# A change to a kernel

A Trainium2 kernel in raw Bass. Each change is traced through the code before it is run; then its result is given, and at the end why.

## The inputs

The reference program's inputs, by name, type and shape:

~~~text
x: float32 [6250, 64]
src: int32 [206250]
dst: int32 [206250]
edge_attr_64: float32 [206250, 64]
L0_gnn_u: float32 [16, 32]
L0_gnn_W1: float32 [128, 128]
L0_gnn_b1: float32 [128]
L0_gnn_W2: float32 [128, 128]
L0_gnn_b2: float32 [128]
L0_gnn_Wa: float32 [128, 224]
L0_gnn_ba: float32 [128]
L0_gnn_Wb: float32 [64, 128]
L0_gnn_bb: float32 [64]
~~~

## The kernel

This version passes the check below. Lines that stand in the diff are not repeated here, as marked.

~~~python
import concourse.bass as bass
from concourse import mybir
from contextlib import ExitStack
N, E, D, H, DU = 6250, 206250, 64, 128, 32
P = 128
TILE = 128
TPG = 4
# ... lines 8 to 24 stand in the diff
def build(nc, x, src_cols, dst_cols, src_rows, dst_rows, ea, u, w1t, b1, w2t, b2, wat, ba, wbt, bb, out):
    f32, bf16, i32 = mybir.dt.float32, mybir.dt.bfloat16, mybir.dt.int32
    ALU = mybir.AluOpType
    ACT = mybir.ActivationFunctionType
# ... lines 29 to 35 stand in the diff
            return ctx.enter_context(nc.sbuf_tensor(name, shape, dt))
        def sem(name):
            return ctx.enter_context(nc.semaphore(name))
# ... lines 39 to 65 stand in the diff
        L = sb("L", [P, UNROLL, H], f32)
        S = sb("S", [P, 4, TPG, TILE], f32)
        h1 = sb("h1", [P, 2, GE], f32)
        h2 = sb("h2", [P, 2, TPG, C], f32)
        cnt = sb("cnt", [P, UNROLL, TPG], f32)
        extra = sb("extra", [P, 2, TPG], f32)
        idx = sb("idx", [P, UNROLL, TPG], i32)
        gidx = sb("gidx", [P, GRING, TPG], i32)
        zeros = sb("zeros", [P, C * 10], f32)
        ident = sb("ident", [P, P], f32)
        tri = sb("tri", [P, P], f32)
        onesf = sb("onesf", [P, P], f32)
# ... lines 78 to 85 stand in the diff
        waa = sb("waa", [H, H], f32)
        wau = sb("wau", [DU, H], f32)
        wb = sb("wb", [H, D], f32)
        u0 = sb("u0", [DU, 1], f32)
        b1b = sb("b1b", [P, H], f32)
        b2b = sb("b2b", [P, H], f32)
        b2w = sb("b2w", [P, 2, H], f32)
        b2p = sb("b2p", [P, 3, H], bf16)
        b2R = sb("b2R", [P, TPG, H], bf16)
# ... lines 95 to 108 stand in the diff
        bank = ctx.enter_context(nc.psum_tensor("bank", [P, 8, 512], f32))
        psDst, psSrc = bank[:, 0, :], bank[:, 1, :]
        def psL1(s):
            return bank[:, 2 + s, :]
# ... lines 113 to 127 stand in the diff
        ln_squared = sem("ln_squared")
        ln_var = sem("ln_var")
        ln_std = sem("ln_std")
        h_ready = sem("h_ready")
        hT_psum = sem("hT_psum")
        hT_ready = sem("hT_ready")
# ... lines 134 to 146 stand in the diff
        ea_in = [sem(f"ea_in{q}") for q in range(4)]
        win_in = [sem(f"win_in{q}") for q in range(UNROLL)]
        bcast_done = sem("bcast_done")
        oh_ready = sem("oh_ready")
        mask_ready = sem("mask_ready")
        extra_ready = sem("extra_ready")
        idx_ready = sem("idx_ready")
        l1_done = sem("l1_done")
        h1_ready = sem("h1_ready")
        l2_done = sem("l2_done")
        h2_ready = sem("h2_ready")
        sum_done = sem("sum_done")
        scat_ready = sem("scat_ready")
# ... lines 160 to 167 stand in the diff
        z_psum = sem("z_psum")
        z_ready = sem("z_ready")
        o_psum = sem("o_psum")
        o_ready = sem("o_ready")
        stored = sem("stored")
        block = ctx.enter_context(nc.Block())
        def live(i, j):
            return not isinstance(i, int) or 0 <= UNROLL * i + j < NG
        def wait(eng, s, value):
            if not isinstance(value, int) or value > 0:
                eng.wait_ge(s, value)
        def run_steps(eng, step, lead, lag):
            for j in range(-lead, UNROLL):
                step(0, j)
            with eng.Fori(1, STEPS - 1) as i:
                for j in range(UNROLL):
                    step(i, j)
            for j in range(UNROLL + lag):
# ... lines 186 to 209 stand in the diff
                g = UNROLL * i + j
                if j % 2 == 0:
# ... lines 212 to 227 stand in the diff
                sp.dma_start(out_v[:, RCH * c:RCH * (c + 1), :], o_sb[:, RCH * c:RCH * (c + 1), :]).then_inc(stored, 16)
            sp.wait_ge(stored, 16 * NCH)
        @block.gpsimd
        def _(pool):
            nc.gpsimd.memset(ident[:, :], 0.0).then_inc(consts, 1)
            nc.gpsimd.memset(tri[:, :], 1.0).then_inc(consts, 1)
            nc.gpsimd.memset(onesf[:, :], 1.0).then_inc(consts, 1)
            nc.gpsimd.memset(onesb[:, :], 1.0).then_inc(consts, 1)
# ... lines 236 to 252 stand in the diff
            pool.reg_load(nought, zeros[0:1, 0:1].bitcast(i32))
            def step(i, j, general):
                if general and live(i, j + GLEAD):
                    s = (j + GLEAD) % GRING
                    n = UNROLL * i + j + GLEAD
                    wait(pool, gathered[s], 16 * TPG * (UNROLL // GRING * i + (j + GLEAD) // GRING))
                    wait(pool, l1_done, n - GRING + 1)
                    nc.gpsimd.tensor_copy(gidx[:, s, :], dstI[:, ds(TPG * n, TPG)]).then_inc(gidx_ready, 1)
                    pool.wait_ge(gidx_ready, n + 1)
                    pool.reg_add(bound, nought, NROWS - 1)
                    for t in range(TPG):
                        nc.gpsimd.indirect_dma_start(out=X[:, s, t, :], out_offset=None, in_=table,
                                                     in_offset=bass.IndirectOffsetOnAxis(ap=gidx[:, s, t:t + 1], axis=0), bounds_check=bound).then_inc(gathered[s], 16)
                if not live(i, j) or j < 0:
                    return
# ... lines 268 to 281 stand in the diff
            with pool.If(general == 0):
                run_steps(pool, lambda i, j: step(i, j, False), 0, 0)
            with pool.If(general == 1):
# ... lines 285 to 294 stand in the diff
            act.dma_start(wb[:, :], wbt).then_inc(wz_in, 16)
            with nc.allow_non_contiguous_dma("two columns of a float per partition"):
                act.dma_start(u0[:, :], u[0:1, :].rearrange("a k -> k a")).then_inc(wz_in, 16)
# ... lines 298 to 314 stand in the diff
                    act.wait_ge(l1_done, g + 1)
                    wait(act, l2_done, g - 1)
                    nc.scalar.activation(h1[:, j % 2, :], psL1(j % 2), ACT.Relu).then_inc(h1_ready, 1)
                if live(i, j - 1):
                    g = UNROLL * i + j - 1
                    act.wait_ge(l2_done, g + 1)
                    wait(act, sum_done, g - 1)
                    nc.scalar.activation(h2[:, (j - 1) % 2, :, 0:H], psL2((j - 1) % 2).rearrange("p (t f) -> p t f", t=TPG), ACT.Relu).then_inc(h2_ready, 1)
                if live(i, j - 2):
                    g = UNROLL * i + j - 2
                    act.wait_ge(sum_done, g + 1)
                    for t in range(TPG):
                        n = TPG * (j - 2 - 4) + t
                        wait(act, added[n % NSETS], 16 * (UNROLL * TPG // NSETS * i + n // NSETS + 1))
                    nc.scalar.activation(scat[:, (j - 2) % 4, :, :].rearrange("p (a t) c -> p a (t c)", a=2), psSum, ACT.Copy).then_inc(scat_ready, 1)
            run_steps(act, step, 0, 2)
            for c in range(NCH + 2):
                if c < NCH:
                    act.wait_ge(aggT_psum, c + 1)
                    if c >= 2:
                        act.wait_ge(z_psum, c - 1)
                    nc.scalar.activation(aggT[:, c % 2, :], bank[:, c % 2, :], ACT.Copy).then_inc(aggT_ready, 1)
                if 1 <= c <= NCH:
                    act.wait_ge(z_psum, c)
                    if c >= 3:
                        act.wait_ge(o_psum, c - 2)
                    nc.scalar.activation(zT[:, (c - 1) % 2, :], bank[:, 2 + (c - 1) % 2, :], ACT.Relu, bias=biasz[:, :]).then_inc(z_ready, 1)
        @block.vector
        def _(dve):
            V = nc.vector
            count = [0]
            def link(ins):
# ... lines 347 to 395 stand in the diff
            link(V.tensor_tensor(b2w[:, 1, :], b2w[:, 0, :], b2p[:, 1, :], ALU.subtract))
            link(V.tensor_copy(b2p[:, 2, :], b2w[:, 1, :]))
# ... lines 398 to 412 stand in the diff
                                                      in1=tri[:, :], op0=ALU.is_equal, op1=ALU.mult, accum_out=cnt[:, j, t:t + 1])
                    mask.then_inc(mask_ready, 1)
                if live(i, j - 1):
                    g = UNROLL * i + j - 1
                    dve.wait_ge(mask_ready, g + 1)
                    wait(dve, idx_ready, g - 1)
                    V.scalar_tensor_tensor(out=extra[:, (j - 1) % 2, :], in0=cnt[:, (j - 1) % UNROLL, :], scalar=1.5, in1=toscrap[:, ds(TPG * g, TPG)],
                                           op0=ALU.is_gt, op1=ALU.mult).then_inc(extra_ready, 1)
                if live(i, j - 2):
# ... lines 422 to 443 stand in the diff
                    dve.wait_ge(o_psum, n + 1)
                    V.tensor_tensor(o_sb[:, RCH * n:RCH * (n + 1), :], bank[:, 4 + n % 2, 0:RCH * D].rearrange("p (r f) -> p r f", r=RCH),
                                    x_sb[:, RCH * n:RCH * (n + 1), :], ALU.add).then_inc(o_ready, 1)
# ... lines 447 to 457 stand in the diff
                        last = T.transpose(bank[0:D, c % 2, r * P:(r + 1) * P], h_sb[:, RCH * c + r, :], ident[:, :])
                    last.then_inc(hT_psum, 1)
                if c >= 1:
                    n = c - 1
                    pe.wait_ge(hT_ready, n + 1)
                    if n >= 2:
                        pe.wait_ge(p_ready, n - 1)
# ... lines 465 to 476 stand in the diff
            def step(i, j, general):
                if live(i, j) and j >= 0:
                    g = UNROLL * i + j
                    pe.wait_ge(oh_ready, g + 1)
                    pe.wait_ge(ea_in[j // 2], 16 * (i + 1))
                    pe.wait_ge(win_in[j], 16 * (i + 1))
                    wait(pe, h1_ready, g - 1)
                    if not general:
                        T.matmul(psL1(j % 2), L[:, j, :], R[:, j, :], start=True, stop=True).then_inc(l1_done, 1)
                    else:
                        T.matmul(psL1(j % 2), L[:, j, :], R[:, j, :], start=True, stop=False)
                        pe.wait_ge(gathered[j % GRING], 16 * TPG * (UNROLL // GRING * i + j // GRING + 1))
                        for t in range(TPG):
                            last = T.matmul(psL1(j % 2)[:, t * TILE:(t + 1) * TILE], X[:, j % GRING, t, :], ident[:, :], start=False, stop=t == TPG - 1)
                        last.then_inc(l1_done, 1)
                if live(i, j - 1) and j - 1 >= -1:
                    g = UNROLL * i + j - 1
                    s = (j - 1) % 2
                    pe.wait_ge(h1_ready, g + 1)
                    wait(pe, h2_ready, g - 1)
                    T.matmul(psL2(s), onesb[:, :], b2R[:, :, :].rearrange("p t f -> p (t f)"), start=True, stop=False)
                    for t in range(TPG):
                        last = T.matmul(psL2(s)[:, t * H:(t + 1) * H], h1[:, s, t * TILE:(t + 1) * TILE], w2[:, :], start=False, stop=t == TPG - 1)
                    last.then_inc(l2_done, 1)
                if live(i, j - 2):
                    g = UNROLL * i + j - 2
                    pe.wait_ge(h2_ready, g + 1)
                    pe.wait_ge(mask_ready, g + 1)
                    wait(pe, scat_ready, g)
                    for t in range(TPG):
                        last = T.matmul(bank[:, 6 + t // 2, (t % 2) * C:(t % 2 + 1) * C], S[:, (j - 2) % 4, t, :], h2[:, (j - 2) % 2, t, :], start=True, stop=True)
                    last.then_inc(sum_done, 1)
                if live(i, j + 2):
                    g = UNROLL * i + j + 2
                    jj = (j + 2) % UNROLL
                    col = i + (j + 2) // UNROLL
                    one = sel[:, ds(col, 1)].broadcast_to([P, P])
                    wait(pe, oh_ready, g)
                    T.matmul(psDst, one, dstR[:, jj, :], start=True, stop=True)
                    wait(pe, mask_ready, g)
                    T.matmul(psSrc, one, srcR[:, jj, :], start=True, stop=True).then_inc(bcast_done, 1)
            general = pe.value_load(mode[0:1, 0:1], min_val=0, max_val=1)
            with pe.If(general == 0):
                run_steps(pe, lambda i, j: step(i, j, False), 2, 2)
            with pe.If(general == 1):
                run_steps(pe, lambda i, j: step(i, j, True), 2, 2)
            pe.wait_ge(scat_ready, NG)
            for c in range(NCH + 2):
                if c < NCH:
                    pe.wait_ge(agg_ready, c + 1)
                    if c >= 2:
                        pe.wait_ge(aggT_ready, c - 1)
                    for r in range(RCH):
                        last = T.transpose(bank[:, c % 2, r * P:(r + 1) * P], agg[:, c % 2, r, :], ident[:, :])
                    last.then_inc(aggT_psum, 1)
                if 1 <= c <= NCH:
                    n = c - 1
                    pe.wait_ge(aggT_ready, n + 1)
                    if n >= 2:
                        pe.wait_ge(z_ready, n - 1)
                    T.matmul(bank[:, 2 + n % 2, :], wax[:, :], hT[:, n * GE:(n + 1) * GE], start=True, stop=False)
                    T.matmul(bank[:, 2 + n % 2, :], waa[:, :], aggT[:, n % 2, :], start=False, stop=True).then_inc(z_psum, 1)
                if c >= 2:
                    n = c - 2
                    pe.wait_ge(z_ready, n + 1)
                    if n >= 2:
                        pe.wait_ge(o_ready, n - 1)
                    for r in range(RCH):
                        last = T.matmul(bank[:, 4 + n % 2, r * D:(r + 1) * D], zT[:, n % 2, r * P:(r + 1) * P], wb[:, :], start=True, stop=True)
                    last.then_inc(o_psum, 1)
def kernel(x, src, dst, edge_attr_64, L0_gnn_u, L0_gnn_W1, L0_gnn_b1, L0_gnn_W2, L0_gnn_b2, L0_gnn_Wa, L0_gnn_ba, L0_gnn_Wb, L0_gnn_bb):
    import numpy as np
    import concourse.bacc as bacc
    from concourse.bass_utils import run_bass_kernel_spmd
    def pad(a, n, fill):
        a = np.asarray(a)
        return np.concatenate([a, np.full((n - a.shape[0],) + a.shape[1:], fill, a.dtype)])
    rows = SELP * UNROLL * GE
    src_p = pad(src, rows, NROWS - 1)
    dst_p = pad(dst, rows, N - 1)
    arrays = {
        "x": pad(x, NROWS, 0),
        "src_cols": np.ascontiguousarray(src_p[:NT * TILE].reshape(NT, TILE).T),
# ... lines 560 to 566 stand in the diff
        "w2t": np.ascontiguousarray(np.asarray(L0_gnn_W2).T),
        "b2": np.asarray(L0_gnn_b2),
        "wat": np.ascontiguousarray(np.asarray(L0_gnn_Wa).T),
        "ba": np.asarray(L0_gnn_ba),
        "wbt": np.ascontiguousarray(np.asarray(L0_gnn_Wb).T),
        "bb": np.asarray(L0_gnn_bb),
    }
    nc = bacc.Bacc("TRN2", target_bir_lowering=False, num_devices=1)
    args = {}
    for name, a in arrays.items():
        args[name] = nc.dram_tensor(f"in_{name}", a.shape, mybir.dt.from_np(a.dtype), kind="ExternalInput").ap()
    out = nc.dram_tensor("out", (NROWS, D), mybir.dt.float32, kind="ExternalOutput").ap()
    build(nc, out=out, **args)
    r = run_bass_kernel_spmd(nc, [{f"in_{name}": a for name, a in arrays.items()}], core_ids=[0])
    return r.results[0]["out"][:N]
~~~

## The check

Each version is built for the chip and then run in the instruction-level simulator with its race detector on. The run must end, and the outputs must be finite and agree with the reference within bounds. A version can fail by a data race, a semaphore race, a deadlock, NaN or inf, wrong values, a read of memory that it has not written, or a refusal by the build. The simulator fills memory that was never written with NaN and refuses most reads of bytes that still belong to an earlier tile. The race detector takes semaphore waits and drains, with what follows from them, as order. Queue order serves between TensorE's matmuls and transposes, except in the row-tile case below; on another engine it does not order a compute instruction's write after an earlier compute instruction's read, whatever the distance. It also counts as data races, when nothing orders them, two engines on one PSUM bank and 32-partition quadrant, reads included; two matmuls from different row tiles of one tiling mode into one bank and quadrant; and two Pool instructions in which different Q7 cores both read or both write the same 16 partitions, the cores being counted from each operand's start partition. A wait on an engine's compute instruction covers its earlier compute instructions. Most reads of SBUF or PSUM bytes last written under another tensor's name are refused, padding included.

## Change 1, to the kernel above

~~~diff
--- before.py
+++ after.py
@@ -8,17 +8,20 @@
 GE = TILE * TPG
 UNROLL = 8
 STEPS = -(-E // (GE * UNROLL))
-NG = STEPS * UNROLL
+NG = -(-E // GE)
 NT = NG * TPG
+PAIRS = -(-NG // 2)
 WIN = 64
 SELP = 64
 RB = -(-N // (P * 4)) * 4
 NROWS = P * RB
 RCH = 4
 NCH = RB // RCH
+HALVES = [(0, 7), (7, NCH)]
 C = H + 1
 SCRAP = N
 GRING, GLEAD = 4, 3
+NACC = 4
 NSETS = 4
 EPS = 1e-5
 assert STEPS <= SELP and N + P < NROWS and N + WIN <= NROWS
@@ -29,7 +32,7 @@
     AX = mybir.AxisListType
     ds = bass.ds
     table = nc.dram_tensor("p_table", (NROWS, H), f32, kind="Internal").ap()
-    sums = [nc.dram_tensor(f"sums{k}", (NROWS, C), f32, kind="Internal").ap() for k in range(NSETS)]
+    sums = nc.dram_tensor("sums", (NSETS * NROWS, C), f32, kind="Internal").ap()
     ctx = ExitStack()
     with ctx:
         def sb(name, shape, dt):
@@ -39,27 +42,29 @@
         x_sb = sb("x_sb", [P, RB, D], f32)
         h_sb = sb("h_sb", [P, RB, D], f32)
         o_sb = h_sb
-        hT = sb("hT", [D, NROWS], f32)
-        regA = sb("regA", [P, max(RB * H, 4 * 2 * GE + 4 * TPG * C + GRING * TPG * H)], f32)
-        sq = regA[:, 0:RB * D].rearrange("p (r f) -> p r f", f=D)
-        p_sb = regA[:, 0:RB * H].rearrange("p (r f) -> p r f", f=H)
+        hT_all = sb("hT", [P, NROWS], f32)
+        hT = hT_all[0:D, :]
+        sq = hT_all[:, NROWS - RB * D:NROWS].rearrange("p (r f) -> p r f", f=D)
+        RW = UNROLL * GE
+        KC = RCH * C
+        regA = sb("regA", [P, max(2 * RW, 4 * 2 * GE + 4 * TPG * C + GRING * TPG * H)], f32)
+        src_ri = regA[:, 0:RW].bitcast(i32).rearrange("p (b e) -> p b e", e=GE)
+        src_rf = regA[:, 0:RW].rearrange("p (b e) -> p b e", e=GE)
+        dst_ri = regA[0:SELP, RW:2 * RW].bitcast(i32).rearrange("p (b e) -> p b e", e=GE)
         R = regA[:, 0:4 * 2 * GE].rearrange("p (q e) -> p q e", q=UNROLL)
         o1 = 4 * 2 * GE
         scat = regA[:, o1:o1 + 4 * TPG * C].rearrange("p (s t c) -> p s t c", s=4, c=C)
         o2 = o1 + 4 * TPG * C
         X = regA[:, o2:o2 + GRING * TPG * H].rearrange("p (s t f) -> p s t f", s=GRING, f=H)
-        RW = UNROLL * GE
-        KC = RCH * C
-        regB = sb("regB", [P, max(2 * RW, 2 * NSETS * KC)], f32)
-        src_ri = regB[:, 0:RW].bitcast(i32).rearrange("p (b e) -> p b e", e=GE)
-        dst_rf = regB[:, RW:2 * RW].rearrange("p (b e) -> p b e", e=GE)
-        dst_ri = dst_rf.bitcast(i32)
-        SA = regB[:, 0:2 * NSETS * KC].rearrange("p (s k c) -> p s k c", s=2, k=NSETS)
+        regB = sb("regB", [P, max(RB * H, NACC * NSETS * KC)], f32)
+        p_sb = regB[:, 0:RB * H].rearrange("p (r f) -> p r f", f=H)
+        SA = regB[:, 0:NACC * NSETS * KC].rearrange("p (s k c) -> p s k c", s=NACC, k=NSETS)
         srcR = sb("srcR", [P, UNROLL, GE], bf16)
         dstR = sb("dstR", [P, UNROLL, GE], bf16)
-        dst0 = sb("dst0", [SELP, UNROLL], f32)
+        far = hT_all[0:SELP, 0:RW // 2].bitcast(bf16)
         srcI = sb("srcI", [P, NT], i32)
         srcF = sb("srcF", [P, NT], f32)
+        home = sb("home", [P, NT], f32)
         toscrap = sb("toscrap", [P, NT], f32)
         dstI = sb("dstI", [P, NT], i32)
         base = sb("base", [1, SELP * UNROLL], i32)
@@ -78,8 +83,11 @@
         onesb = sb("onesb", [P, P], bf16)
         sel = sb("sel", [P, SELP], bf16)
         winrow = sb("winrow", [P, 1], f32)
+        oh_row = sb("oh_row", [P, 1], f32)
         scrapc = sb("scrapc", [P, 1], f32)
         epsc = sb("epsc", [P, 1], f32)
+        midc = sb("midc", [P, 2], f32)
+        tabrow = sb("tabrow", [P, TPG], f32)
         w1x = sb("w1x", [D, H], f32)
         w2 = sb("w2", [H, H], f32)
         wax = sb("wax", [D, H], f32)
@@ -95,14 +103,14 @@
         bac = sb("bac", [H, 1], f32)
         biasz = sb("biasz", [H, 1], f32)
         bbb = sb("bbb", [P, D], f32)
-        stat = sb("stat", [P, 4, RB], f32)
+        stat = sb("stat", [P, 5, RB], f32)
         viol = sb("viol", [P, 6], f32)
         mode = sb("mode", [1, 1], i32)
         rc = sb("rc", [P, 2, RCH], f32)
         def take(width, at=[0]):
             at[0] += width
             return regA[:, at[0] - width:at[0]]
-        s4, s2, s1 = take(4 * KC), take(2 * KC), take(KC)
+        s2, s1 = take(2 * KC), take(KC)
         agg = take(2 * GE).rearrange("p (s r f) -> p s r f", s=2, f=H)
         aggT = take(2 * GE).rearrange("p (s e) -> p s e", s=2)
         zT = take(2 * GE).rearrange("p (s e) -> p s e", s=2)
@@ -113,15 +121,19 @@
         def psL2(s):
             return bank[:, 4 + s, :]
         psSum = bank[:, 6:8, 0:2 * C]
-        x_in = sem("x_in")
-        rows_in = sem("rows_in")
-        cols_in = sem("cols_in")
+        x_in = [sem(f"x_in{n}") for n in range(2)]
+        src_rows_in = sem("src_rows_in")
+        dst_rows_in = sem("dst_rows_in")
+        src_cols_in = sem("src_cols_in")
+        dst_cols_in = sem("dst_cols_in")
         base_in = sem("base_in")
-        w_in = sem("w_in")
+        w1_in = sem("w1_in")
+        w2_in = sem("w2_in")
+        b2_in = sem("b2_in")
         wz_in = sem("wz_in")
         consts = sem("consts")
         zeroed = sem("zeroed")
-        sums_zeroed = [sem(f"sums_zeroed{k}") for k in range(NSETS)]
+        sums_zeroed = sem("sums_zeroed")
         dve_step = sem("dve_step")
         act_step = sem("act_step")
         ln_centred = sem("ln_centred")
@@ -134,13 +146,17 @@
         p_psum = sem("p_psum")
         p_ready = sem("p_ready")
         table_stored = sem("table_stored")
-        viol_ready = sem("viol_ready")
+        far_ready = sem("far_ready")
         viol_sum = sem("viol_sum")
         mode_ready = sem("mode_ready")
-        src_masked = sem("src_masked")
+        src_high = sem("src_high")
         srcR_ready = sem("srcR_ready")
-        tables_ready = sem("tables_ready")
-        x_used = sem("x_used")
+        dstR_ready = sem("dstR_ready")
+        srcF_ready = sem("srcF_ready")
+        toscrap_ready = sem("toscrap_ready")
+        home_ready = sem("home_ready")
+        sel_ready = sem("sel_ready")
+        b2_ready = sem("b2_ready")
         xbb_ready = sem("xbb_ready")
         zb_psum = sem("zb_psum")
         biasz_ready = sem("biasz_ready")
@@ -160,8 +176,8 @@
         added = [sem(f"added{k}") for k in range(NSETS)]
         gidx_ready = sem("gidx_ready")
         gathered = [sem(f"gathered{s}") for s in range(GRING)]
-        acc_in = [sem(f"acc_in{s}") for s in range(2)]
-        s4_done = sem("s4_done")
+        acc_in = [sem(f"acc_in{s}") for s in range(NACC)]
+        s2_done = sem("s2_done")
         agg_ready = sem("agg_ready")
         aggT_psum = sem("aggT_psum")
         aggT_ready = sem("aggT_ready")
@@ -186,24 +202,26 @@
                 step(STEPS - 1, j)
         @block.sync
         def _(sp):
-            sp.dma_start(x_sb[:, :, :], x.rearrange("(p r) f -> p r f", p=P)).then_inc(x_in, 16)
-            sp.dma_start(dst_ri[0:SELP, :, :], dst_rows).then_inc(rows_in, 16)
-            sp.dma_start(src_ri[0:SELP, :, :], src_rows).then_inc(rows_in, 16)
-            sp.dma_start(src_ri[SELP:P, :, :], src_rows).then_inc(rows_in, 16)
-            sp.dma_start(w1x[:, :], w1t[0:D, :]).then_inc(w_in, 16)
-            sp.dma_start(b1b[:, :], b1.partition_broadcast(P)).then_inc(w_in, 16)
-            sp.dma_start(b2b[:, :], b2.partition_broadcast(P)).then_inc(w_in, 16)
-            sp.dma_start(w2[:, :], w2t).then_inc(w_in, 16)
-            sp.dma_start(L[0:D, :, :], w1t[D:2 * D, :].unsqueeze(1).broadcast_to([D, UNROLL, H])).then_inc(w_in, 16)
-            sp.dma_start(srcI[:, :], src_cols).then_inc(cols_in, 16)
-            sp.dma_start(dstI[:, :], dst_cols).then_inc(cols_in, 16)
+            x_v = x.rearrange("(p r) f -> p r f", p=P)
+            for n, (c0, c1) in enumerate(HALVES):
+                sp.dma_start(x_sb[:, RCH * c0:RCH * c1, :], x_v[:, RCH * c0:RCH * c1, :]).then_inc(x_in[n], 16)
+            sp.dma_start(dst_ri, dst_rows).then_inc(dst_rows_in, 16)
+            sp.dma_start(src_ri[0:SELP, :, :], src_rows).then_inc(src_rows_in, 16)
+            sp.dma_start(src_ri[SELP:P, :, :], src_rows).then_inc(src_rows_in, 16)
+            sp.dma_start(w1x[:, :], w1t[0:D, :]).then_inc(w1_in, 16)
+            sp.dma_start(b1b[:, :], b1.partition_broadcast(P)).then_inc(w1_in, 16)
+            sp.dma_start(L[0:D, :, :], w1t[D:2 * D, :].unsqueeze(1).broadcast_to([D, UNROLL, H])).then_inc(w2_in, 16)
+            sp.dma_start(w2[:, :], w2t).then_inc(w2_in, 16)
             with nc.allow_non_contiguous_dma("first dst of each group"):
                 sp.dma_start(base[0:1, :], dst_rows[:, :, 0:1].rearrange("(a s) b o -> a (s b o)", a=1)).then_inc(base_in, 16)
-            sp.wait_ge(p_ready, NCH)
-            sp.dma_start(table.rearrange("(p r) f -> p r f", p=P), p_sb).then_inc(table_stored, 16)
-            sp.wait_ge(table_stored, 16)
+            table_v = table.rearrange("(p r) f -> p r f", p=P)
+            for c0, c1 in HALVES:
+                sp.wait_ge(p_ready, c1)
+                sp.dma_start(table_v[:, RCH * c0:RCH * c1, :], p_sb[:, RCH * c0:RCH * c1, :]).then_inc(table_stored, 16)
+            sp.wait_ge(srcR_ready, 1)
+            sp.wait_ge(dstR_ready, 1)
             sp.wait_ge(base_in, 16)
-            sp.wait_ge(w_in, 16 * 5)
+            sp.wait_ge(w2_in, 32)
             def step(i, j):
                 if not live(i, j):
                     return
@@ -212,16 +230,16 @@
                     wait(sp, l1_done, g - UNROLL + 2)
                     sp.dma_start(R[0:D, j:j + 2, :], ea[ds(4 * i + j // 2, 1)].rearrange("o f (q e) -> (o f) q e", q=2)).then_inc(ea_in[j // 2], 16)
                 wait(sp, l1_done, g - UNROLL + 1)
+                wait(sp, table_stored, 32)
                 row = sp.value_load(base[0:1, ds(g, 1)], min_val=0, max_val=N - 1)
                 sp.dma_start(L[D:P, j, :], table[ds(row, WIN), :]).then_inc(win_in[j], 16)
             run_steps(sp, step, 0, 0)
             for k in range(NSETS):
-                sp.wait_ge(added[k], 16 * STEPS * UNROLL * TPG // NSETS)
+                sp.wait_ge(added[k], 16 * -(-(NT - k) // NSETS))
+            sums_v = sums.rearrange("(k p r) c -> p k (r c)", k=NSETS, p=P)
             for c in range(NCH):
-                if c >= 2:
-                    sp.wait_ge(s4_done, c - 1)
-                for k in range(NSETS):
-                    sp.dma_start(SA[:, c % 2, k, :], sums[k].rearrange("(p r) c -> p (r c)", p=P)[:, c * KC:(c + 1) * KC]).then_inc(acc_in[c % 2], 16)
+                wait(sp, s2_done, c - NACC + 1)
+                sp.dma_start(SA[:, c % NACC, :, :], sums_v[:, :, c * KC:(c + 1) * KC]).then_inc(acc_in[c % NACC], 16)
             out_v = out.rearrange("(p r) f -> p r f", p=P)
             for c in range(NCH):
                 sp.wait_ge(o_ready, c + 1)
@@ -236,17 +254,26 @@
             nc.gpsimd.memset(h2[:, :, :, H:C], 1.0).then_inc(consts, 1)
             nc.gpsimd.iota(winrow[:, :], [[0, 1]], base=-D, channel_multiplier=1, allow_small_or_imprecise_dtypes=True).then_inc(consts, 1)
             nc.gpsimd.iota(scrapc[:, :], [[0, 1]], base=SCRAP, channel_multiplier=1, allow_small_or_imprecise_dtypes=True).then_inc(consts, 1)
-            pool.wait_ge(consts, 7)
+            nc.gpsimd.iota(tabrow[:, :], [[NROWS, TPG]], base=0, channel_multiplier=0, allow_small_or_imprecise_dtypes=True).then_inc(consts, 1)
+            pool.wait_ge(consts, 8)
             nc.gpsimd.affine_select(out=ident[:, :], in_=ident[:, :], compare_op=ALU.not_equal, fill=1.0, base=0,
                                     pattern=[[-1, P]], channel_multiplier=1).then_inc(consts, 1)
             nc.gpsimd.affine_select(out=tri[:, :], in_=tri[:, :], compare_op=ALU.is_ge, fill=0.0, base=0,
                                     pattern=[[-1, P]], channel_multiplier=1).then_inc(consts, 1)
-            pool.wait_ge(x_used, 1)
+            pool.wait_ge(src_high, 2)
+            pool.wait_ge(consts, 10)
+            nc.gpsimd.tensor_tensor(srcR[SELP:P], src_rf[SELP:P], srcR[SELP:P], ALU.subtract).then_inc(srcR_ready, 1)
+            pool.wait_ge(srcF_ready, 1)
+            pool.wait_ge(srcR_ready, 1)
+            nc.gpsimd.tensor_tensor(home[:, :].rearrange("p (g t) -> p g t", t=TPG), srcF[:, :].rearrange("p (g t) -> p g t", t=TPG),
+                                    tabrow[:, :].unsqueeze(1).broadcast_to([P, NG, TPG]), ALU.add).then_inc(home_ready, 1)
+            pool.wait_ge(ln_centred, 2)
             pool.wait_ge(wz_in, 16 * 7)
             nc.gpsimd.tensor_tensor(x_sb[:, :, :], x_sb[:, :, :], bbb[:, :].unsqueeze(1).broadcast_to([P, RB, D]), ALU.add).then_inc(xbb_ready, 1)
             pool.wait_ge(mode_ready, 1)
-            pool.wait_ge(table_stored, 16)
-            pool.wait_ge(cols_in, 32)
+            pool.wait_ge(table_stored, 32)
+            pool.wait_ge(dst_cols_in, 16)
+            pool.wait_ge(sums_zeroed, 16 * NSETS)
             nought = pool.alloc_register("nought")
             bound = pool.alloc_register("bound")
             pool.wait_ge(zeroed, 1)
@@ -268,14 +295,12 @@
                 g = UNROLL * i + j
                 for t in range(TPG):
                     k = (TPG * j + t) % NSETS
-                    if isinstance(i, int) and i == 0 and TPG * j + t < NSETS:
-                        pool.wait_ge(sums_zeroed[k], 16)
                     wait(pool, added[k], 16 * (UNROLL * TPG // NSETS * i + (TPG * j + t) // NSETS))
                     if t == 0:
                         pool.wait_ge(idx_ready, g + 1)
                         pool.wait_ge(scat_ready, g + 1)
-                    pool.reg_add(bound, nought, NROWS - 1)
-                    nc.gpsimd.indirect_dma_start(out=sums[k], out_offset=bass.IndirectOffsetOnAxis(ap=idx[:, j, t:t + 1], axis=0),
+                    pool.reg_add(bound, nought, NSETS * NROWS - 1)
+                    nc.gpsimd.indirect_dma_start(out=sums, out_offset=bass.IndirectOffsetOnAxis(ap=idx[:, j, t:t + 1], axis=0),
                                                  in_=scat[:, j % 4, t, :], in_offset=None, bounds_check=bound,
                                                  compute_op=ALU.add).then_inc(added[k], 16)
             general = pool.value_load(mode[0:1, 0:1], min_val=0, max_val=1)
@@ -285,10 +310,8 @@
                 run_steps(pool, lambda i, j: step(i, j, True), GLEAD, 0)
         @block.scalar
         def _(act):
-            act.wait_ge(zeroed, 1)
-            for k in range(NSETS):
-                act.dma_start(sums[k].rearrange("(p a b) c -> p a (b c)", p=P, b=4),
-                              zeros[:, 0:4 * C].unsqueeze(1).broadcast_to([P, RB // 4, 4 * C])).then_inc(sums_zeroed[k], 16)
+            act.dma_start(b2b[:, :], b2.partition_broadcast(P)).then_inc(b2_in, 16)
+            act.dma_start(srcI[:, :], src_cols).then_inc(src_cols_in, 16)
             act.dma_start(wax[:, :], wat[0:D, :]).then_inc(wz_in, 16)
             act.dma_start(waa[:, :], wat[D:D + H, :]).then_inc(wz_in, 16)
             act.dma_start(wau[:, :], wat[D + H:D + H + DU, :]).then_inc(wz_in, 16)
@@ -298,17 +321,39 @@
                 act.dma_start(bac[:, :], ba.rearrange("(k a) -> k a", a=1)).then_inc(wz_in, 16)
             act.dma_start(bbb[:, :], bb.partition_broadcast(P)).then_inc(wz_in, 16)
             act.wait_ge(ln_centred, 1)
-            nc.scalar.activation(sq, h_sb[:, :, :], ACT.Square).then_inc(ln_squared, 1)
+            (a0, a1), (a2, a3) = [(RCH * c0, RCH * c1) for c0, c1 in HALVES]
+            nc.scalar.activation(sq[:, a0:a1, :], h_sb[:, a0:a1, :], ACT.Square).then_inc(ln_squared, 1)
+            act.wait_ge(ln_centred, 2)
+            nc.scalar.activation(sq[:, a2:a3, :], h_sb[:, a2:a3, :], ACT.Square).then_inc(ln_squared, 1)
+            act.wait_ge(src_rows_in, 32)
+            nc.scalar.activation(srcR[:, :, :], src_ri, ACT.Copy).then_inc(src_high, 1)
+            act.wait_ge(src_high, 1)
+            nc.scalar.activation(src_rf[SELP:P], src_ri[SELP:P], ACT.Copy).then_inc(src_high, 1)
             act.wait_ge(ln_var, 1)
-            nc.scalar.activation(stat[:, 2, :], stat[:, 1, :], ACT.Sqrt, bias=epsc[:, :], scale=1.0 / D).then_inc(ln_std, 1)
+            nc.scalar.activation(stat[:, 2, a0:a1], stat[:, 1, a0:a1], ACT.Sqrt, bias=epsc[:, :], scale=1.0 / D).then_inc(ln_std, 1)
+            act.wait_ge(ln_var, 2)
+            nc.scalar.activation(stat[:, 2, a2:a3], stat[:, 1, a2:a3], ACT.Sqrt, bias=epsc[:, :], scale=1.0 / D).then_inc(ln_std, 1)
+            act.wait_ge(dstR_ready, 1)
+            act.wait_ge(zeroed, 4)
+            nc.scalar.activation(far, dstR[0:SELP].rearrange("p b e -> p (b e)"), ACT.Abs, bias=midc[0:SELP, 0:1]).then_inc(act_step, 1)
+            act.wait_ge(act_step, 1)
+            nc.scalar.activation(far, far, ACT.Relu, bias=midc[0:SELP, 1:2], accum_out=viol[0:SELP, 1:2]).then_inc(far_ready, 1)
+            act.wait_ge(far_ready, 1)
             for c in range(NCH):
                 act.wait_ge(hT_psum, c + 1)
                 nc.scalar.activation(hT[:, c * GE:(c + 1) * GE], bank[0:D, c % 2, :], ACT.Copy).then_inc(hT_ready, 1)
-            act.wait_ge(src_masked, 2)
-            nc.scalar.activation(srcR[:, :, :], src_ri, ACT.Copy).then_inc(srcR_ready, 1)
+            act.wait_ge(zeroed, 4)
+            act.dma_start(dstI[:, :], dst_cols).then_inc(dst_cols_in, 16)
+            for k in range(NSETS):
+                act.dma_start(sums[k * NROWS:(k + 1) * NROWS, :].rearrange("(p a b) c -> p a (b c)", p=P, b=4),
+                              zeros[:, 0:4 * C].unsqueeze(1).broadcast_to([P, RB // 4, 4 * C])).then_inc(sums_zeroed, 16)
+            act.wait_ge(src_cols_in, 16)
+            nc.scalar.activation(srcF[:, :], srcI[:, :], ACT.Copy).then_inc(srcF_ready, 1)
+            act.wait_ge(srcF_ready, 1)
+            act.wait_ge(consts, 10)
+            nc.scalar.activation(toscrap[:, :], srcF[:, :], ACT.Identity, bias=scrapc[:, :], scale=-1.0).then_inc(toscrap_ready, 1)
             act.wait_ge(zb_psum, 1)
             nc.scalar.activation(biasz[:, :], bank[:, 6, 0:1], ACT.Identity, bias=bac[:, :]).then_inc(biasz_ready, 1)
-            act.wait_ge(table_stored, 16)
             def step(i, j):
                 if live(i, j):
                     g = UNROLL * i + j
@@ -347,49 +392,28 @@
                 count[0] += 1
                 ins.then_inc(dve_step, 1)
                 dve.wait_ge(dve_step, count[0])
+            half = (WIN - 1) / 2
             V.memset(zeros[:, :], 0.0).then_inc(zeroed, 1)
             V.memset(epsc[:, :], EPS).then_inc(zeroed, 1)
+            V.memset(midc[:, 0:1], -half)
+            V.memset(midc[:, 1:2], -half - 0.5).then_inc(zeroed, 1)
             V.memset(dstR[SELP:P, :, :], 0.0)
-            link(V.memset(viol[:, :], 0.0))
-            dve.wait_ge(x_in, 16)
-            link(V.tensor_reduce(stat[:, 0, :], x_sb[:, :, :], axis=AX.X, op=ALU.add))
-            link(V.tensor_scalar(stat[:, 3, :], stat[:, 0, :], 1.0 / D, None, ALU.mult))
-            V.tensor_tensor(h_sb[:, :, :], x_sb[:, :, :], stat[:, 3, :].unsqueeze(2).broadcast_to([P, RB, D]), ALU.subtract).then_inc(ln_centred, 1)
-            dve.wait_ge(rows_in, 48)
-            V.tensor_scalar(src_ri[0:SELP], src_ri[0:SELP], 127, None, ALU.bitwise_and).then_inc(src_masked, 1)
-            V.tensor_scalar(src_ri[SELP:P], src_ri[SELP:P], 0x7fffff80, None, ALU.bitwise_and).then_inc(src_masked, 1)
-            dve.wait_ge(ln_squared, 1)
-            V.tensor_reduce(stat[:, 1, :], sq, axis=AX.X, op=ALU.add).then_inc(ln_var, 1)
-            link(V.tensor_copy(dst0[:, :], dst_ri[0:SELP, :, 0]))
-            dve.wait_ge(ln_std, 1)
-            link(V.reciprocal(stat[:, 0, :], stat[:, 2, :]))
-            V.scalar_tensor_tensor(out=h_sb[:, :, :], in0=h_sb[:, :, :], scalar=0.0, in1=stat[:, 0, :].unsqueeze(2).broadcast_to([P, RB, D]),
-                                   op0=ALU.max, op1=ALU.mult).then_inc(h_ready, 1)
-            dve.wait_ge(h_ready, 1)
-            V.memset(viol[:, 5:6], 0.0).then_inc(x_used, 1)
-            dve.wait_ge(w_in, 16 * 5)
-            def evacuate(c):
-                dve.wait_ge(p_psum, c + 1)
-                V.tensor_tensor(p_sb[:, RCH * c:RCH * (c + 1), :], bank[:, 2 + c % 2, :].rearrange("p (r f) -> p r f", r=RCH),
-                                b1b[:, :].unsqueeze(1).broadcast_to([P, RCH, H]), ALU.add).then_inc(p_ready, 1)
-            for c in range(NCH):
-                evacuate(c)
-            half = (WIN - 1) / 2
-            link(V.scalar_tensor_tensor(out=dst_rf[0:SELP], in0=dst_ri[0:SELP], scalar=half, in1=dst0[:, :].unsqueeze(2).broadcast_to([SELP, UNROLL, GE]),
-                                        op0=ALU.subtract, op1=ALU.subtract))
-            link(V.tensor_reduce(viol[0:SELP, 0:1], dst_rf[0:SELP], axis=AX.XY, op=ALU.max, apply_absolute_value=True))
-            V.tensor_scalar(viol[:, 1:2], viol[:, 0:1], half + 0.5, None, ALU.is_gt).then_inc(viol_ready, 1)
-            dve.wait_ge(viol_sum, 1)
-            link(V.tensor_scalar(viol[:, 2:3], bank[:, 7, 0:1], 0.0, None, ALU.is_gt))
-            V.tensor_copy(mode[0:1, 0:1], viol[0:1, 2:3]).then_inc(mode_ready, 1)
-            link(V.tensor_scalar(viol[:, 3:4], viol[:, 2:3], -1.0, 1.0, ALU.mult, ALU.add))
-            link(V.tensor_scalar(viol[:, 4:5], viol[:, 2:3], -1000.0 - half, half, ALU.mult, ALU.add))
-            link(V.tensor_scalar(dstR[0:SELP], dst_rf[0:SELP], viol[0:SELP, 3:4], viol[0:SELP, 4:5], ALU.mult, ALU.add))
-            dve.wait_ge(consts, 9)
-            link(V.tensor_tensor(sel[:, :], ident[:, 0:SELP], ident[:, SELP:2 * SELP], ALU.add))
-            dve.wait_ge(cols_in, 32)
-            link(V.tensor_copy(srcF[:, :], srcI[:, :]))
-            link(V.tensor_scalar(toscrap[:, :], srcF[:, :], -1.0, scrapc[:, :], ALU.mult, ALU.add))
+            V.memset(viol[:, :], 0.0).then_inc(zeroed, 1)
+            for n, (c0, c1) in enumerate(HALVES):
+                r0, r1 = RCH * c0, RCH * c1
+                dve.wait_ge(x_in[n], 16)
+                link(V.tensor_reduce(stat[:, 0, r0:r1], x_sb[:, r0:r1, :], axis=AX.X, op=ALU.add))
+                link(V.tensor_scalar(stat[:, 3, r0:r1], stat[:, 0, r0:r1], 1.0 / D, None, ALU.mult))
+                V.tensor_tensor(h_sb[:, r0:r1, :], x_sb[:, r0:r1, :], stat[:, 3, r0:r1].unsqueeze(2).broadcast_to([P, r1 - r0, D]), ALU.subtract).then_inc(ln_centred, 1)
+            for n, (c0, c1) in enumerate(HALVES):
+                r0, r1 = RCH * c0, RCH * c1
+                dve.wait_ge(ln_squared, n + 1)
+                V.tensor_reduce(stat[:, 1, r0:r1], sq[:, r0:r1, :], axis=AX.X, op=ALU.add).then_inc(ln_var, 1)
+            dve.wait_ge(dst_rows_in, 16)
+            V.tensor_tensor(dstR[0:SELP], dst_ri, dst_ri[:, :, 0:1].broadcast_to([SELP, UNROLL, GE]), ALU.subtract).then_inc(dstR_ready, 1)
+            dve.wait_ge(consts, 10)
+            dve.wait_ge(b2_in, 16)
+            V.tensor_tensor(sel[:, :], ident[:, 0:SELP], ident[:, SELP:2 * SELP], ALU.add).then_inc(sel_ready, 1)
             link(V.tensor_copy(b2p[:, 0, :], b2b[:, :]))
             link(V.tensor_tensor(b2w[:, 0, :], b2b[:, :], b2p[:, 0, :], ALU.subtract))
             link(V.tensor_copy(b2p[:, 1, :], b2w[:, 0, :]))
@@ -398,15 +422,31 @@
             link(V.tensor_scalar(b2w[:, 0, :], b2p[:, 0, :], ident[:, 0:1], None, ALU.mult))
             link(V.scalar_tensor_tensor(out=b2w[:, 1, :], in0=b2p[:, 1, :], scalar=ident[:, 1:2], in1=b2w[:, 0, :], op0=ALU.mult, op1=ALU.add))
             link(V.scalar_tensor_tensor(out=b2w[:, 0, :], in0=b2p[:, 2, :], scalar=ident[:, 2:3], in1=b2w[:, 1, :], op0=ALU.mult, op1=ALU.add))
-            V.tensor_copy(b2R[:, :, :], b2w[:, 0, :].unsqueeze(1).broadcast_to([P, TPG, H])).then_inc(tables_ready, 1)
-            dve.wait_ge(tables_ready, 1)
-            dve.wait_ge(table_stored, 16)
+            V.tensor_copy(b2R[:, :, :], b2w[:, 0, :].unsqueeze(1).broadcast_to([P, TPG, H])).then_inc(b2_ready, 1)
+            for n, (c0, c1) in enumerate(HALVES):
+                r0, r1 = RCH * c0, RCH * c1
+                dve.wait_ge(ln_std, n + 1)
+                link(V.reciprocal(stat[:, 4, r0:r1], stat[:, 2, r0:r1]))
+                V.scalar_tensor_tensor(out=h_sb[:, r0:r1, :], in0=h_sb[:, r0:r1, :], scalar=0.0, in1=stat[:, 4, r0:r1].unsqueeze(2).broadcast_to([P, r1 - r0, D]),
+                                       op0=ALU.max, op1=ALU.mult).then_inc(h_ready, 1)
+            dve.wait_ge(viol_sum, 1)
+            link(V.tensor_scalar(viol[:, 2:3], bank[:, 7, 0:1], 0.0, None, ALU.is_gt))
+            V.tensor_copy(mode[0:1, 0:1], viol[0:1, 2:3]).then_inc(mode_ready, 1)
+            link(V.scalar_tensor_tensor(out=oh_row[:, :], in0=viol[:, 2:3], scalar=-1e6, in1=winrow[:, :], op0=ALU.mult, op1=ALU.add))
+            dve.wait_ge(w1_in, 32)
+            for c in range(NCH):
+                dve.wait_ge(p_psum, c + 1)
+                V.tensor_tensor(p_sb[:, RCH * c:RCH * (c + 1), :], bank[:, 2 + c % 2, :].rearrange("p (r f) -> p r f", r=RCH),
+                                b1b[:, :].unsqueeze(1).broadcast_to([P, RCH, H]), ALU.add).then_inc(p_ready, 1)
+            dve.wait_ge(srcF_ready, 1)
+            dve.wait_ge(toscrap_ready, 1)
+            dve.wait_ge(home_ready, 1)
             def step(i, j):
                 if live(i, j):
                     g = UNROLL * i + j
                     dve.wait_ge(bcast_done, g + 1)
                     wait(dve, l1_done, g - UNROLL + 1)
-                    V.tensor_scalar(R[D:P, j, :], psDst[D:P, :], winrow[D:P, :], None, ALU.is_equal).then_inc(oh_ready, 1)
+                    V.tensor_scalar(R[D:P, j, :], psDst[D:P, :], oh_row[D:P, :], None, ALU.is_equal).then_inc(oh_ready, 1)
                     wait(dve, sum_done, g - 3)
                     for t in range(TPG):
                         mask = V.scalar_tensor_tensor(out=S[:, j % 4, t, :], in0=psSrc[:, t * TILE:(t + 1) * TILE], scalar=srcF[:, ds(TPG * g + t, 1)],
@@ -422,22 +462,22 @@
                     g = UNROLL * i + j - 2
                     dve.wait_ge(extra_ready, g + 1)
                     wait(dve, scat_ready, g - 3)
-                    V.tensor_tensor(idx[:, (j - 2) % UNROLL, :], extra[:, (j - 2) % 2, :], srcF[:, ds(TPG * g, TPG)], ALU.add).then_inc(idx_ready, 1)
+                    V.tensor_tensor(idx[:, (j - 2) % UNROLL, :], extra[:, (j - 2) % 2, :], home[:, ds(TPG * g, TPG)], ALU.add).then_inc(idx_ready, 1)
             run_steps(dve, step, 0, 2)
             dve.wait_ge(xbb_ready, 1)
             for c in range(NCH + 2):
                 if c < NCH:
-                    s = c % 2
-                    dve.wait_ge(acc_in[s], 16 * NSETS * (c // 2 + 1))
-                    V.tensor_tensor(s2, SA[:, s, 0:2, :].rearrange("p k c -> p (k c)"), SA[:, s, 2:4, :].rearrange("p k c -> p (k c)"), ALU.add).then_inc(s4_done, 1)
-                    dve.wait_ge(s4_done, c + 1)
+                    s = c % NACC
+                    dve.wait_ge(acc_in[s], 16 * (c // NACC + 1))
+                    V.tensor_tensor(s2, SA[:, s, 0:2, :].rearrange("p k c -> p (k c)"), SA[:, s, 2:4, :].rearrange("p k c -> p (k c)"), ALU.add).then_inc(s2_done, 1)
+                    dve.wait_ge(s2_done, c + 1)
                     link(V.tensor_tensor(s1, s2[:, 0:KC], s2[:, KC:2 * KC], ALU.add))
                     s1v = s1.rearrange("p (r c) -> p r c", r=RCH)
                     link(V.tensor_scalar(rc[:, 0, :], s1v[:, :, H], 1.0, None, ALU.max))
                     link(V.reciprocal(rc[:, 1, :], rc[:, 0, :]))
                     if c >= 2:
                         dve.wait_ge(aggT_psum, c - 1)
-                    V.tensor_tensor(agg[:, s, :, :], s1v[:, :, 0:H], rc[:, 1, :].unsqueeze(2).broadcast_to([P, RCH, H]), ALU.mult).then_inc(agg_ready, 1)
+                    V.tensor_tensor(agg[:, c % 2, :, :], s1v[:, :, 0:H], rc[:, 1, :].unsqueeze(2).broadcast_to([P, RCH, H]), ALU.mult).then_inc(agg_ready, 1)
                     dve.wait_ge(agg_ready, c + 1)
                 if c >= 2:
                     n = c - 2
@@ -447,11 +487,15 @@
         @block.tensor
         def _(pe):
             T = nc.tensor
-            pe.wait_ge(consts, 9)
-            pe.wait_ge(h_ready, 1)
-            pe.wait_ge(w_in, 16 * 5)
+            pe.wait_ge(consts, 10)
+            pe.wait_ge(w1_in, 32)
+            pe.wait_ge(far_ready, 1)
+            T.matmul(bank[:, 7, 0:1], onesf[:, :], viol[:, 1:2], start=True, stop=True).then_inc(viol_sum, 1)
             for c in range(NCH + 1):
                 if c < NCH:
+                    for n, (c0, _) in enumerate(HALVES):
+                        if c == c0:
+                            pe.wait_ge(h_ready, n + 1)
                     if c >= 2:
                         pe.wait_ge(hT_ready, c - 1)
                     for r in range(RCH):
@@ -465,12 +509,13 @@
                     for r in range(RCH):
                         last = T.matmul(bank[:, 2 + n % 2, r * H:(r + 1) * H], hT[:, n * GE + r * P:n * GE + (r + 1) * P], w1x[:, :], start=True, stop=True)
                     last.then_inc(p_psum, 1)
-            pe.wait_ge(viol_ready, 1)
-            T.matmul(bank[:, 7, 0:1], onesf[:, :], viol[:, 1:2], start=True, stop=True).then_inc(viol_sum, 1)
             pe.wait_ge(wz_in, 16 * 7)
             T.matmul(bank[:, 6, 0:1], wau[:, :], u0[:, :], start=True, stop=True).then_inc(zb_psum, 1)
-            pe.wait_ge(tables_ready, 1)
+            pe.wait_ge(sel_ready, 1)
+            pe.wait_ge(b2_ready, 1)
             pe.wait_ge(srcR_ready, 1)
+            pe.wait_ge(dstR_ready, 1)
+            pe.wait_ge(w2_in, 32)
             pe.wait_ge(mode_ready, 1)
             pe.wait_ge(biasz_ready, 1)
             pe.wait_ge(p_ready, NCH)
@@ -560,7 +605,7 @@
         "dst_cols": np.ascontiguousarray(dst_p[:NT * TILE].reshape(NT, TILE).T),
         "src_rows": src_p.reshape(SELP, UNROLL, GE),
         "dst_rows": dst_p.reshape(SELP, UNROLL, GE),
-        "ea": np.ascontiguousarray(pad(edge_attr_64, NG * GE, 0).reshape(NG // 2, 2 * GE, D).transpose(0, 2, 1)),
+        "ea": np.ascontiguousarray(pad(edge_attr_64, PAIRS * 2 * GE, 0).reshape(PAIRS, 2 * GE, D).transpose(0, 2, 1)),
         "u": np.asarray(L0_gnn_u),
         "w1t": np.ascontiguousarray(np.asarray(L0_gnn_W1).T),
         "b1": np.asarray(L0_gnn_b1),
~~~

### Trace

1. Hunks in order.
 - Constants: NG 408 to 403, NT 1612, PAIRS 202, HALVES, NACC 4.
 - `sums` becomes one DRAM tensor of 4*6656 rows.
 - SBUF aliases: `sq` and `far` in `hT_all`, row indices in regA, `p_sb` and `SA` in regB. New `home`, `oh_row`, `midc`, `tabrow`, `stat` slot 4. `s4` is dropped.
 - Semaphores split: `x_in`, row and column loads, weights; `sums_zeroed` becomes one.
 - sync: halves, two table stores, four-deep SA ring.
 - gpsimd: `tabrow`, low part of `srcR`, `home`, new bound.
 - scalar: Square and Sqrt halves, source split, `far` test, `srcF`, `toscrap`.
 - vector: `dstR` difference, halves, `oh_row`, new waits.
 - tensor: violation matmul first, split waits. Host: `ea` padding.

2. Trip counts. E/512 rounds up to 403, and STEPS is 51. The register loop has i = 1..49, where `live` is always true. Its furthest lookahead is 49*8+7+3 = 402, below 403. In the last pass i = 50 gives groups 400, 401, 402. The edge pairs are 4*50+0 = 200 and 201, inside 202. `added[k]` gets 403 increments of 16, which matches ceil((1612-k)/4) = 403 for k = 0..3. PE's final `scat_ready` of 403 also matches.

3. Space, bytes per partition: x_sb and h_sb 26624, hT_all 26624, regA 32832, regB 33024, srcR and dstR 16384, five NT arrays 32240, base 2048, L 4096, S 8192, h1 4096, h2 4128, zeros 5160, and the remainder about 10.3 KB. The total is near 206 KB, under the roughly 208 KiB (212992 bytes) the Trainium skill's SBUF page gives as usable.

4. Can `sq`, `far` and `hT` clobber one another? `sq` takes columns 3328..6655 and `far` columns 0..2047. Chunk c = 6 of `hT` is the first to enter `sq`, but ACT has already waited `ln_var` 2, after both DVE reductions. `far` is written and read on ACT with `act_step` 1 and `far_ready` 1 waited between accesses. The overlaps close.

5. Row indices in regA: `src_ri` is columns 0..4095, `dst_ri` 4096..8191. R starts being overwritten by sync after `srcR_ready` and `dstR_ready`. `srcR_ready` comes from Pool after `src_high` 2, so ACT's two reads and Pool's read are done. DVE writes `R[D:P]` after `bcast_done`, and PE waited `srcR_ready`. `scat` overwrites `dst_ri` on ACT, which waited `dstR_ready`. X is gathered by Pool after `mode_ready`, a later DVE instruction than the `dstR` subtraction. Each reader is covered.

6. Source values: ACT stores bf16(src) in all `srcR` partitions. It waits `src_high` 1 and converts rows 64..127 in place to fp32; Pool subtracts. For src up to 6655 the remainder is at most 31 in size, exact in bf16. `sel` sums rows col and col+64, so psSrc gets the exact source. For `dstR`, rows 64..127 are zeroed by the first memset.

7. Mode: half is 31.5. `far` is |d-31.5|, then Relu(far-32). d = 0 or 63 gives 31.5, hence 0; d = 64 gives 32.5, hence 0.5; d = -1 also gives 0.5. bf16 rounding of larger distances stays above 32. `accum_out` fills `viol[0:64,1:2]`; the memset behind `zeroed` 4 supplies the other rows. PE waits `far_ready`, whose ACT chain includes `zeroed` 4. In general mode `oh_row` is about -1e6, matching no distance. In window mode it equals `winrow`.

8. Are the DVE halves ordered? Rows 0..27 and 28..51 are disjoint. `stat` slot 0 and 3 steps use `link`; `h_sb` is read by ACT and rewritten only after `ln_std`, a later ACT instruction than Square. `stat` slot 4 is written then linked. PE waits `h_ready` 1 at c = 0 and 2 at c = 7, where row 28 starts.

9. Deadlock check. ACT needs `dstR_ready`, which needs only DMAs, earlier DVE work and ACT's two Squares, which stand before that wait. DVE waits `viol_sum`, from PE after `far_ready`, which needs no later DVE item. PE's transposes, ACT's `hT` copies and DVE's `p_sb` evacuations form a forward chain. Pool's `home` waits `srcF_ready`, after ACT's `hT` loop, and nothing there waits for `home`. Constants: 8 increments, then two affine selects make 10; every wait on 10 can be met.

10. Pool cores: the `srcR` subtraction starts at partition 64 and is bracketed by waits on `consts` 10 and `srcR_ready` 1. `home`, the `x_sb` addition and later copies all start at partition 0, so the same core serves each partition. `ln_centred` 2 replaces `x_used`, and DVE's reads of x are finished by then.

11. p_sb and SA share regB. Two table stores share a semaphore, but readers wait for the full 32. SA loading follows `added[k]` and sync's own `table_stored` wait. Chunk c = 4 waits `s2_done` 1, so slot 0 is consumed; c = 12 waits 9, which covers chunk 8. `acc_in[c % 4]` reaches 16, 32, 48, 64. `s2` is linked before reuse, and `agg_ready` guards `s1`. The regA tail buffers reach column 4619, past R into `scat`; R and `scat` are finished by `added`.

12. The merged `sums`: do scatters of different t collide? `home` adds 0, 6656, 13312, 19968 by t, and k = (4j+t)%4 = t. A duplicate becomes k*6656+6250+p, at most k*6656+6377, still in its own region. The same region is ordered by `wait(pool, added[k], ...)`. The bound is 26623. DMAs to different regions are unordered but touch disjoint rows; the skill warns of lost accumulation only on the same bytes. The printed lines do not decide whether the detector treats an indirect target by row or by tensor.

13. Zeroing: four DMAs add 64 to `sums_zeroed`, and Pool waits 64 before any scatter. `zeros` is covered by `zeroed` 4. `dstI` is covered by `dst_cols_in` 16. `srcF`, `toscrap` and `home` have DVE waits before the loop. `tabrow` and `scrapc` precede `consts` 10.

14. PSUM: bank 7 is written by PE, read by DVE, then reused only after `mode_ready`; bank 6 is guarded by `biasz_ready`. No bank is shared unguarded.

15. Weighing: no certain fault was found. The riskiest new access is the unordered scatters into one `sums` tensor; the `home` offset plus `wait(pool, added[k], ...)` closes it by address. A data race report from coarse tracking remains the main residual risk. The forecast is a pass.

Verdict before the run: it passes the check (chance of passing: 75 in 100).

### Result

The version passed the check.

## Why change 1 passed

A near version failed with a data race:

~~~text
RaceCondition: Serialization hazard (Pool instruction with Q7 core 4 reading SBUF partitions 64-79 then Pool instruction with Q7 core 0 reading SBUF partitions 64-79): the earlier instruction is Pool instruction #15 and engine Pool is only synchronized with Pool instructions through #13 when the current instruction issues; two Q7 cores both reading, or both writing, the same 16 SBUF partitions at the same time can corrupt data and hang the Pool engine (seen on trn2 hardware). Make the Pool engine wait for the earlier instruction's completion before it issues the current one.
Earlier instruction:
[cut]
~~~

From that version to this one:

~~~diff
--- before.py
+++ after.py
@@ -262,6 +262,8 @@
                                     pattern=[[-1, P]], channel_multiplier=1).then_inc(consts, 1)
             pool.wait_ge(src_high, 2)
+            pool.wait_ge(consts, 10)
             nc.gpsimd.tensor_tensor(srcR[SELP:P], src_rf[SELP:P], srcR[SELP:P], ALU.subtract).then_inc(srcR_ready, 1)
             pool.wait_ge(srcF_ready, 1)
+            pool.wait_ge(srcR_ready, 1)
             nc.gpsimd.tensor_tensor(home[:, :].rearrange("p (g t) -> p g t", t=TPG), srcF[:, :].rearrange("p (g t) -> p g t", t=TPG),
                                     tabrow[:, :].unsqueeze(1).broadcast_to([P, NG, TPG]), ALU.add).then_inc(home_ready, 1)
@@ -298,5 +300,5 @@
                         pool.wait_ge(idx_ready, g + 1)
                         pool.wait_ge(scat_ready, g + 1)
-                    pool.reg_add(bound, nought, NROWS - 1)
+                    pool.reg_add(bound, nought, NSETS * NROWS - 1)
                     nc.gpsimd.indirect_dma_start(out=sums, out_offset=bass.IndirectOffsetOnAxis(ap=idx[:, j, t:t + 1], axis=0),
                                                  in_=scat[:, j % 4, t, :], in_offset=None, bounds_check=bound,
~~~

The easiest place to break is Pool's `srcR` subtraction. Its operands are sliced `[SELP:P]`, so they start at partition 64. The settled rule counts Q7 cores from the operand's start, so core 0 handles partitions 64-79 there. In an instruction starting at partition 0, core 4 handles them.

Just before it stand two `affine_select` instructions that start at partition 0. `pool.wait_ge(src_high, 2)` waits on ACT and gives no order against them. `pool.wait_ge(consts, 10)` does: eight increments come from the memsets and iotas and two from the `affine_select` pair, so 10 means both have completed.

The near version lacks that wait. Its message names core 4 reading partitions 64-79 and then core 0 reading them, which fits an `affine_select` followed by the subtraction. The pair is cut from the message, but the two `affine_select` instructions are the only Pool instructions before the subtraction that read SBUF; the memsets and iotas only write. So instruction #15 is one of the two.

`pool.wait_ge(srcR_ready, 1)` guards the opposite change of start, from the subtraction to `home`, which starts at 0. `srcF_ready` comes from ACT, which has not waited on `srcR_ready`, so it gives no order against the subtraction. No run removes only that wait, so its separate need is not run. The third line that differs, the bound `NSETS * NROWS - 1`, lets the scatters reach all four regions of `sums` and orders no Pool instruction.

The rule is in the message, and the GPSIMD page agrees that consecutive Pool instructions are no barrier between cores.

On a chip. No chip run of this version is shown, and a pass in the simulator leaves that open.

The trace in hindsight. The forecast was right. Step 10 decided it: it names the change of start to partition 64 and both waits. Step 15 ranked the scatters into `sums` as the riskiest access instead, so the Pool core overlap was closed but not weighed as the main risk.

Two details are false. Step 6 says that rows 64..127 of `dstR` are zeroed "by the first memset"; that memset is the fifth of the six on the vector engine. Step 11 says "`acc_in[c % 4]` reaches 16, 32, 48, 64". Only slot 0, with chunks 0, 4, 8 and 12, reaches 64; slots 1 to 3 take three chunks each and stop at 48. The waits still match.

Step 12's doubt is settled for this simulator: it reported no race between the scatters into the merged tensor. Step 3 rested on an unitemised remainder of about 10.3 KB; the build accepted the space.

To carry over. When a change adds a Pool compute instruction whose operands start at a partition other than 0, check that a wait or an explicit drain orders it after each earlier Pool instruction in which a different Q7 core also reads, or also writes, the same 16 partitions, and that the later Pool instructions back at start 0 that pair with it in the same way are ordered after it in turn.
